# A change to a kernel

A Trainium2 kernel in raw Bass. Each change is traced through the code before it is run; then its result is given, and at the end why.

## The inputs

From the reference program:

~~~python
kernel_name = 'mk_prb_d2_jaxref_r8_c5fa6e'
~~~

The reference program's inputs, by name, type and shape:

~~~text
L0_attn_inputs: float32 [4, 1024, 128]
L0_attn_Wqkv_w: float32 [3072, 128]
L0_attn_Wqkv_b: float32 [3072]
L0_attn_Wo_w: float32 [128, 1024]
L0_attn_Wo_b: float32 [128]
L0_attn_ghost: float32 [16]
L0_ffn_w_gate: float32 [352, 128]
L0_ffn_w_up: float32 [352, 128]
L0_ffn_w_down: float32 [128, 352]
L1_attn_Wq: float32 [8, 128, 128]
L1_attn_bq: float32 [8, 128]
L1_attn_Wk: float32 [8, 128, 128]
L1_attn_bk: float32 [8, 128]
L1_attn_Wv: float32 [8, 128, 128]
L1_attn_bv: float32 [8, 128]
L1_attn_Wo: float32 [8, 128, 128]
L1_attn_bo: float32 [8, 128]
L1_attn_ln1_s: float32 [8, 128]
L1_attn_ln1_b: float32 [8, 128]
L1_attn_W1: float32 [8, 128, 512]
L1_attn_b1: float32 [8, 512]
L1_attn_W2: float32 [8, 512, 128]
L1_attn_b2: float32 [8, 128]
L1_attn_ln2_s: float32 [8, 128]
L1_attn_ln2_b: float32 [8, 128]
L1_ffn_router_w: float32 [128, 8]
L1_ffn_router_b: float32 [8]
L1_ffn_w1: float32 [8, 128, 512]
L1_ffn_b1: float32 [8, 512]
L1_ffn_w2: float32 [8, 512, 128]
L1_ffn_b2: float32 [8, 128]
~~~

## The kernel

This version passes the check below. Parts that the changes do not touch are left out, as marked.

~~~python
from contextlib import ExitStack
import concourse.bass as bass
from concourse import mybir
ALU = mybir.AluOpType
ACT = mybir.ActivationFunctionType
AX = mybir.AxisListType
F32 = mybir.dt.float32
F32R = mybir.dt.float32r
BF16 = mybir.dt.bfloat16
U32 = mybir.dt.uint32
P = 128
BATCH, SEQ, D = 4, 1024, 128
TILES = BATCH * SEQ // P
TB = SEQ // P
CH = 512
CHUNKS = BATCH * SEQ // CH
TC = CH // P
HEADS, DH = 16, 64
PAIRS = HEADS // 2
# ... lines 20 to 22 left out
LAYERS, FF, FC = 8, 512, 4
EXPERTS = 8
EPS_OUTER, EPS_LN, EPS_ATTN = 1e-5, 1e-6, 1e-6
MASKED = -1e30
UNITS_MOE = (2 * BATCH * SEQ) // CH + EXPERTS - 1
ROW = D + 4
GATE0, FIRST, X0, SECOND, GATE1 = 0, 1, 2, ROW - 2, ROW - 1
INTEGER = 1.5 * 2 ** 23
class Count:
    def __init__(self, ctx, nc, name, per_turn=0, credit=0):
        self.sem = ctx.enter_context(nc.semaphore(name))
        self.per_turn, self.credit = per_turn, credit
    def at(self, turn, n):
        return turn * self.per_turn + (n + self.credit)
def sbuf(ctx, nc, name, shape, dt=F32):
    return ctx.enter_context(nc.sbuf_tensor(name, shape, dt))
def psum(ctx, nc, name, shape, dt=F32):
    return ctx.enter_context(nc.psum_tensor(name, shape, dt))
class Chain:
    def __init__(self, eng, count, turn=0):
        self.eng, self.count, self.turn, self.n = eng, count, turn, 0
    def link(self, ins):
        self.n += 1
        ins.then_inc(self.count.sem, 1)
        self.eng.wait_ge(self.count.sem, self.count.at(self.turn, self.n))
# ... lines 48 to 51 left out
def fp4_round_trip(dve, chain, src, dst, bmax, scale, rinv, t0, t1, nb):
# ... lines 53 to 56 left out
    link = chain.link
    link(dve.tensor_reduce(bmax, blocks(src), AX.X, ALU.max, apply_absolute_value=True))
    link(dve.tensor_scalar(scale, bmax, 1.0 / 6.0, 1e-12, ALU.mult, ALU.max))
    link(dve.reciprocal(rinv, scale))
    link(dve.tensor_scalar(rinv, rinv, BELOW, None, ALU.mult))
    link(dve.tensor_tensor(blocks(t0), blocks(src), spread(rinv), ALU.mult))
    link(dve.tensor_scalar(t1.bitcast(U32), t0.bitcast(U32), EXPONENT_BITS, None, ALU.bitwise_and))
    link(dve.tensor_scalar(t1, t1, 1.0, ROUNDER, ALU.max, ALU.mult))
    link(dve.tensor_tensor(t0, t0, t1, ALU.add))
    link(dve.tensor_tensor(t0, t0, t1, ALU.subtract))
    link(dve.tensor_tensor(blocks(dst), blocks(t0), spread(scale), ALU.mult))
FP4_LINKS = 10
def make_constants(pool, k):
    pool.memset(k.ident[:], 0.0).then_inc(k.made.sem, 1)
    pool.memset(k.eps_outer[:], EPS_OUTER).then_inc(k.made.sem, 1)
# ... lines 72 to 76 left out
def make_sink(pool, k):
    pool.memset(k.sink[:], 0.0).then_inc(k.made.sem, 1)
    pool.iota(k.sink_id[:], pattern=[[CH, UNITS_MOE], [P, TC]], base=2 * BATCH * SEQ, channel_multiplier=1)        .then_inc(k.made.sem, 1)
    pool.wait_ge(k.made.sem, CONSTANTS + 3)
    for col in (FIRST, SECOND):
# ... lines 82 to 87 stand in the diff
    with ExitStack() as ctx:
        w_raw = sbuf(ctx, nc, "w_raw", [P, 3 * HEADS * DH])
        raw.w_rows = w_rows = sbuf(ctx, nc, "w_rows", [P, 6, D])
        raw.wd_rows = wd_rows = sbuf(ctx, nc, "wd_rows", [P, INNER])
        raw.bias_b = bias_b = sbuf(ctx, nc, "bias_b", [P, D])
# ... lines 93 to 99 stand in the diff
        w_max = sbuf(ctx, nc, "w_block_max", [P, 6 * D // QB])
        w_scale = sbuf(ctx, nc, "w_scale", [P, 6 * D // QB])
        w_rinv = sbuf(ctx, nc, "w_scale_inverse", [P, 6 * D // QB])
        bank = [psum(ctx, nc, f"n1_bank{i}", [P, CH]) for i in range(8)]
        GATE, DOWN = 4, 6
        def count(name):
            return Count(ctx, nc, f"n1_{name}")
        stat, aggregated, shift_links, shifted = (count(n) for n in (
            "stat", "aggregated", "shift_links", "shifted"))
        wlinks, wturned, wkept = count("weight_links"), count("weight_turned"), count("weight_kept")
        normed, turned, hi_kept, lo_kept = (count(n) for n in ("x_normed", "x_turned", "x_hi_kept", "x_lo_kept"))
        biased, w_split, const_made = count("biased"), count("qkv_weights_split"), count("attn_constants_made")
        def hold(eng, cnt, n):
            if n > 0:
                eng.wait_ge(cnt.sem, n)
        def chunk(c):
            return slice(c * CH, (c + 1) * CH)
# ... lines 117 to 121 left out
        def _(pool):
            def invert_root(b):
                at = slice(b * TB, (b + 1) * TB)
                pool.wait_ge(aggregated.sem, b + 1)
# ... lines 126 to 136 stand in the diff
            for b in range(1, BATCH):
                invert_root(b)
            make_sink(pool, k)
            pool.wait_ge(raw.loaded, 96)
            for c in range(CHUNKS):
                pool.wait_ge(normed.sem, c + 1)
                out = k.resid[:, c * TC:(c + 1) * TC, :]
                pool.tensor_tensor(out, out, bias_b[:].unsqueeze(1).broadcast_to([P, TC, D]), ALU.add)\
                    .then_inc(biased.sem, 1)
        @block.tensor
        def _(pe):
# ... lines 148 to 153 left out
            for c in range(CHUNKS):
                if c == 2:
                    turn_weights()
                pe.wait_ge(normed.sem, c + 1)
                hold(pe, lo_kept, c - 3)
                for t in range(TC):
                    ins = pe.transpose(bank[c % 4][:, t * P:(t + 1) * P], xn[:, c % 4, t, :], k.ident[:])
                ins.then_inc(turned.sem, 1)
# ... lines 162 to 166 left out
        def _(act):
            def normalise(c):
                act.wait_ge(shifted.sem, c // 2 + 1)
                hold(act, turned, c - 3)
                for t in range(TC):
                    n = c * TC + t
                    ins = act.activation(xn[:, c % 4, t, :], k.resid[:, n, :], ACT.Identity,
                                         bias=raw.shift[:, n:n + 1], scale=k.rstd[:, n:n + 1])
                ins.then_inc(normed.sem, 1)
            def keep_hi(c):
                act.wait_ge(turned.sem, c + 1)
                act.activation(k.x_hi[:, chunk(c)], bank[c % 4][:], ACT.Copy).then_inc(hi_kept.sem, 1)
# ... lines 179 to 185 left out
            act.activation(raw.w_hi[:], w_raw[:], ACT.Copy).then_inc(w_split.sem, 1)
# ... lines 187 to 195 left out
        def _(dve):
            def statistics(b):
                dve.wait_ge(raw.x_loaded[b], 16)
                for t in range(b * TB, (b + 1) * TB):
                    dve.bn_stats(stats[:, t, :], k.resid[:, t, :]).then_inc(stat.sem, 1)
                dve.wait_ge(stat.sem, (b + 1) * TB)
                for t in range(b * TB, (b + 1) * TB):
                    ins = dve.bn_aggr(k.mv[:, t, :], stats[:, t, :])
                ins.then_inc(aggregated.sem, 1)
# ... lines 205 to 208 left out
            def low_half(c):
                dve.wait_ge(hi_kept.sem, c + 1)
                dve.tensor_tensor(k.x_lo[:, chunk(c)], bank[c % 4][:], k.x_hi[:, chunk(c)].bitcast(F32),
                                  ALU.subtract).then_inc(lo_kept.sem, 1)
# ... lines 213 to 228 left out
TURNS = BATCH * PAIRS
# ... lines 230 to 232 left out
def attention_constants(pool, nc, raw, made):
# ... lines 234 to 248 left out
    for j in range(2):
        for part, at in ((slice(0, P), 64 * j - 64), (slice(0, DH), 64 * j)):
# ... lines 251 to 261 left out
class Slots:
    def __init__(self, ctx, nc):
        self.free = [Count(ctx, nc, f"work_free{s}") for s in range(2)]
        self.place, self.filled = {}, [0, 0]
        turn = 0
        for t in range(-1, TURNS + 1):
# ... lines 268 to 274 left out
        slot, before = self.place[fill]
        if before:
            pe.wait_ge(self.free[slot].sem, before)
    def wait_done(self, pe, *fill):
        slot, before = self.place[fill]
        pe.wait_ge(self.free[slot].sem, before + 1)
    def release(self, ins, *fill):
        ins.then_inc(self.free[self.place[fill][0]].sem, 1)
def lives(t):
# ... lines 284 to 289 stand in the diff
        [("rows", t, 10)] * lives(t) + [("rows", t, 11)] * lives(t)
        + [("qk", n, 0), ("qk", n, 1)] * lives(n),
        [("rows", n, 0), ("rows", n, 1)] * lives(n) + [("neg", t, 1)] * lives(t) + [("den", t - 1, 1)] * lives(t - 1),
        [("rows", n, 2), ("rows", n, 3)] * lives(n) + [("ffn_x", n)] * lives(n)
        + [("out", t - 1, 1)] * second(t - 1),
        [("rows", n, 4), ("rows", n, 5)] * lives(n) + [("den", t, 0)] * lives(t)
        + [("ffn_up", n)] * lives(n) + [("v", n, 0)] * (lives(n) and n % 2 == 0),
        [("rows", n, 6), ("rows", n, 7)] * lives(n) + [("neg", n, 0)] * lives(n)
        + [("ffn_h", t)] * lives(t) + [("v", n, 1)] * (lives(n) and n % 2 == 0),
        [("rows", n, 8), ("rows", n, 9)] * lives(n) + [("ffn_down", t)] * lives(t) + [("out", t, 0)] * second(t),
    ]
    return [fill for step in steps for fill in step]
def attention(nc, k, raw, x):
    with ExitStack() as ctx:
# ... lines 304 to 308 left out
        v_sb = sbuf(ctx, nc, "v_sb", [P, 2, TB, 2 * P])
# ... lines 310 to 320 left out
        slots = Slots(ctx, nc)
        fin = sbuf(ctx, nc, "ffn_x_raw", [P, 2, D])
        fx = sbuf(ctx, nc, "ffn_x", [P, D])
# ... lines 324 to 332 left out
        def count(name, per):
            return Count(ctx, nc, name, per)
# ... lines 335 to 339 left out
        turned = count("neg_turned", 2)
# ... lines 341 to 364 left out
        def hold(eng, cnt, n):
            if n > 0:
                eng.wait_ge(cnt.sem, n)
# ... lines 368 to 381 left out
        def _(sp):
# ... lines 383 to 388 left out
            sp.dma_start(k.sorted_rows.rearrange("(u p t) c -> p u (t c)", t=TC, p=P),
                         flat(k.sink).unsqueeze(1).broadcast_to([P, UNITS_MOE, TC * ROW]))              .then_inc(k.rows_cleared, 16)
# ... lines 391 to 393 left out
        def _(pe):
            def project(n, halved):
# ... lines 396 to 398 left out
                for which in range(2):
# ... lines 400 to 403 left out
                    pe.matmul(to, w_lo[:, w], k.x_hi[:, x], start=False, stop=True).then_inc(projected.sem, 1)
            def rows(n, r):
# ... lines 406 to 408 left out
                slots.wait_free(pe, "rows", n, r)
# ... lines 410 to 463 left out
            def turn_neg(t, g):
                slots.wait_free(pe, "neg", t, g)
                pe.wait_ge(steps.sem, steps.at(t, 2 + 3 * g))
                pe.transpose(work[:, slots.at("neg", t, g), 0, 0:P], raw.neg_cols[:, g, :].bitcast(F32), k.ident[:])\
                  .then_inc(turned.sem, 1)
# ... lines 469 to 561 left out
        def _(act):
            def keep_high(n, halved):
                p, par = n // 8 * 2 + n % 2, n % 2
                for which, to in enumerate((q_hi, k_hi)):
                    act.wait_ge(projected.sem, projected.at(n, 2 * halved + which + 1))
                    act.activation(to[:, par, halved * CH:(halved + 1) * CH],
                                   work[:, slots.at("qk", n, halved), which, :], ACT.Identity,
                                   bias=bqk[:, which * PAIRS + p:which * PAIRS + p + 1]).then_inc(hi_out.sem, 1)
# ... lines 570 to 580 left out
            def copy_av(t, g):
# ... lines 582 to 584 left out
                act.activation(av_raw[:, g, :], av[:], ACT.Copy).then_inc(av_out.sem, 1)
            def invert(t, g):
# ... lines 587 to 590 left out
                slots.release(act.activation(rden[:], work[:, slots.at("den", t, g), 0, :], ACT.Ln,
                                             bias=ghost[:, p:p + 1]), "den", t, g)
                slots.wait_done(act, "den", t, g)
                act.activation(rden[:], rden[:], ACT.Exp, scale=-1.0).then_inc(inverted.sem, 1)
            def ffn_normalise(m):
# ... lines 596 to 598 left out
                act.activation(fx[:], fin[:, m % 2, :], ACT.Identity, bias=raw.shift[:, m:m + 1],
                               scale=k.rstd[:, m:m + 1]).then_inc(x_normed.sem, 1)
# ... lines 601 to 609 left out
            def ffn_sigmoid(m):
                act.wait_ge(clamped.sem, m + 1)
                act.activation(sig[:], sig[:], ACT.Exp, scale=-1.0).then_inc(sig_made.sem, 1)
                act.wait_ge(sig_made.sem, sig_made.at(m, 1))
                act.activation(sig[:], sig[:], ACT.Ln, bias=raw.ones[:, 0:1]).then_inc(sig_made.sem, 1)
                act.wait_ge(sig_made.sem, sig_made.at(m, 2))
                act.activation(sig[:], sig[:], ACT.Exp, scale=-1.0).then_inc(sig_made.sem, 1)
# ... lines 617 to 659 left out
        def _(dve):
# ... lines 661 to 668 left out
            def split_neg(n, g):
                chain = Chain(dve, steps, n)
                chain.n = 2 * g
                cols = raw.neg_cols[:, g, :].rearrange("p (h a) -> p h a", h=2)
                slots.wait_done(dve, "rows", n, 3 if g == 0 else 11)
                if g:
                    slots.wait_done(dve, "rows", n, 10)
# ... lines 676 to 679 left out
            def spread_neg(t, g):
                dve.wait_ge(turned.sem, turned.at(t, g + 1))
# ... lines 682 to 714 left out
            def block_scales(chain, src, top, scale, rinv, ready):
# ... lines 716 to 719 left out
                dve.tensor_scalar(rinv[:], rinv[:], BELOW, None, ALU.mult).then_inc(chain.count.sem, 1)
# ... lines 721 to 727 left out
            def ffn_binades_x(m):
                dve.wait_ge(x_pool.sem, x_pool.at(m, 1))
                hold(dve, x_turned, m)
                binades(Chain(dve, x_binade, m), fx_t[0][:], fx_t[1][:]).then_inc(x_binade.sem, 1)
# ... lines 732 to 739 left out
            def ffn_binades_h(m):
                dve.wait_ge(h_div.sem, m + 1)
                hold(dve, h_turned, m)
                binades(Chain(dve, h_links, m), fh_t[0][:], fh_t[1][:]).then_inc(h_links.sem, 1)
            def ffn_round_h(m):
                chain = Chain(dve, h_links, m)
# ... lines 746 to 756 left out
            for t in range(-1, TURNS + 1):
# ... lines 758 to 772 left out
                for step in range(2, 6):
# ... lines 774 to 780 left out
                    if step == 2 and lives(t - 1):
# ... lines 782 to 793 left out
                        ffn_binades_h(t)
                    if step == 3 and now:
                        ffn_round_h(t)
                    if step == 4 and then:
# ... lines 798 to 803 stand in the diff
                g, j, c0 = unit(u)
                n = t * UNITS + u
                pool.wait_ge(exped.sem, 2 * n + 2)
                if diagonal(u):
# ... lines 808 to 824 left out
            def ffn_divide_x(m):
                pool.wait_ge(x_scaled.sem, x_scaled.at(m, 4))
                hold(pool, x_pool, x_pool.at(m, 0))
                pool.tensor_tensor(blocks(fx_t[0][:]), blocks(fx[:]), spread(fx_rinv[:]), ALU.mult)\
                    .then_inc(x_pool.sem, 1)
            def ffn_round_x(m):
# ... lines 831 to 835 left out
                pool.tensor_tensor(blocks(fx_t[1][:]), blocks(fx_t[0][:]), spread(fx_scale[:]), ALU.mult)\
                    .then_inc(x_pool.sem, 1)
            def ffn_gate(m):
                pool.wait_ge(clamped.sem, m + 1)
                pool.tensor_tensor(gu[:, 0, :], gu[:, 0, :], gu[:, 1, :], ALU.mult).then_inc(h_made.sem, 1)
            def ffn_h(m):
                pool.wait_ge(sig_made.sem, sig_made.at(m, 3))
                pool.wait_ge(h_made.sem, h_made.at(m, 1))
                pool.tensor_tensor(fh, gu[:, 0, :], sig[:], ALU.mult).then_inc(h_made.sem, 1)
            def ffn_divide_h(m):
                pool.wait_ge(h_scaled.sem, h_scaled.at(m, 4))
                hold(pool, hq_done, m)
                pool.tensor_tensor(blocks(fh_t[0][:]), blocks(fh), spread(fh_rinv[:]), ALU.mult)\
                    .then_inc(h_div.sem, 1)
            def ffn_scale_back_h(m):
                pool.wait_ge(h_links.sem, h_links.at(m, 4))
                pool.tensor_tensor(blocks(fh_t[1][:]), blocks(fh_t[0][:]), spread(fh_scale[:]), ALU.mult)\
                    .then_inc(hq_done.sem, 1)
            ffn_divide_x(0)
            for t in range(-1, TURNS):
                for u in range(UNITS):
                    if lives(t):
                        total(t, u)
                    if u == 0 and lives(t):
                        ffn_h(t)
                    if u == 1 and lives(t + 1):
                        ffn_round_x(t + 1)
                    if u == 4 and lives(t):
                        ffn_divide_h(t)
                    if u == 7 and lives(t):
                        ffn_scale_back_h(t)
                    if u == 9 and lives(t + 1):
# ... lines 868 to 879 stand in the diff
        logits = sbuf(ctx, nc, "logits", [P, TILES, EXPERTS])
        best = sbuf(ctx, nc, "best", [P, TILES, 8])
        which = sbuf(ctx, nc, "which", [P, TILES, 8], U32)
        whichf = sbuf(ctx, nc, "which_f", [P, TILES, 2])
        number = sbuf(ctx, nc, "expert_number", [P, EXPERTS])
        unit_at = sbuf(ctx, nc, "unit_number", [P, UNITS_MOE])
        token = sbuf(ctx, nc, "token_number", [P, TILES], U32)
        earlier = sbuf(ctx, nc, "earlier_rows", [P, P], BF16)
        ones = sbuf(ctx, nc, "count_ones", [P, P], BF16)
        gap = sbuf(ctx, nc, "gap", [P, TILES])
        second = sbuf(ctx, nc, "second", [P, TILES])
        hit = [sbuf(ctx, nc, f"hit{i}", [P, TILES, EXPERTS]) for i in range(2)]
        both = sbuf(ctx, nc, "hit_both", [P, TILES + 1, EXPERTS], BF16)
        ntile = sbuf(ctx, nc, "expert_units", [P, EXPERTS])
        run = [sbuf(ctx, nc, f"unit_run{i}", [P, 4 + EXPERTS]) for i in range(2)]
        first = sbuf(ctx, nc, "first_unit", [P, EXPERTS])
        place = sbuf(ctx, nc, "place", [P, TILES, EXPERTS])
        slot = sbuf(ctx, nc, "slot_f", [P, 2, TILES])
        ended = sbuf(ctx, nc, "units_ended", [P, UNITS_MOE, EXPERTS])
        owner = sbuf(ctx, nc, "unit_owner", [P, UNITS_MOE])
        bank = [psum(ctx, nc, f"route_bank{i}", [P, CH]) for i in range(8)]
        XT, LT, LB, RANK = 0, 2, 4, 6
# ... lines 902 to 915 stand in the diff
        def chunk(c):
            return slice(c * CH, (c + 1) * CH)
        block = ctx.enter_context(nc.Block())
        @block.sync
        def _(sp):
            sp.dma_start(rw[:], router_w).then_inc(loaded.sem, 16)
            sp.dma_start(rbias[:], router_b.rearrange("(e a) -> e a", a=1)).then_inc(loaded.sem, 16)
# ... lines 923 to 951 stand in the diff
            pool.memset(both[:, TILES, :], 0.0).then_inc(made.sem, 1)
            for i in range(2):
                pool.memset(run[i][:], 0.0).then_inc(made.sem, 1)
            pool.iota(token[:], pattern=[[P, TILES]], base=0, channel_multiplier=1).then_inc(made.sem, 1)
            pool.wait_ge(made.sem, MADE + 5)
            pool.tensor_copy(k.rows[:, :, FIRST], token[:]).then_inc(made.sem, 1)
            pool.wait_ge(made.sem, MADE + 6)
# ... lines 959 to 972 stand in the diff
                ins.then_inc(turned.sem, 1)
            def turn_logits(c):
                pe.wait_ge(log_out.sem, c + 1)
                hold(pe, log_kept, c - 1)
                for t in range(TC):
                    ins = pe.transpose(bank[LB + c % 2][:, t * EXPERTS:(t + 1) * EXPERTS],
                                       logT[:, c % 2, t * P:(t + 1) * P], k.ident[0:EXPERTS, 0:EXPERTS])
                ins.then_inc(log_turned.sem, 1)
            pe.wait_ge(loaded.sem, 32)
            turn_x(0)
# ... lines 983 to 989 stand in the diff
                if c:
                    turn_logits(c - 1)
            turn_logits(CHUNKS - 1)
            rank = bank[RANK][:, 0:(TILES + 1) * EXPERTS].rearrange("p (t e) -> p t e", e=EXPERTS)
            pe.wait_ge(made.sem, MADE + 5)
            pe.wait_ge(links.sem, 4)
            pe.matmul(rank, earlier[:], both[:], start=True, stop=False)
            for t in range(TILES):
                rest = TILES - t
                ins = pe.matmul(rank[:, t + 1:, :], ones[:],
                                both[:, t:t + 1, :].broadcast_to([P, rest, EXPERTS]),
                                start=False, stop=(t == TILES - 1))
            ins.then_inc(ranked.sem, 1)
# ... lines 1003 to 1018 stand in the diff
                act.activation(logT[:, c % 2, :], bank[LT + c % 2][0:EXPERTS, :], ACT.Identity, bias=rbias[:])\
                   .then_inc(log_out.sem, 1)
            act.preload_act_table_set("natural_log_exp_and_others")
            act.wait_ge(loaded.sem, 32)
            for c in range(CHUNKS):
                normalise(c)
                if c:
                    keep(c - 1)
                if c > 1:
                    bias(c - 2)
            keep(CHUNKS - 1)
            bias(CHUNKS - 2)
            bias(CHUNKS - 1)
            act.wait_ge(links.sem, 5)
# ... lines 1033 to 1045 stand in the diff
                   .then_inc(log_kept.sem, 1)
                dve.wait_ge(log_kept.sem, c + 1)
                for t in range(c * TC, (c + 1) * TC):
                    dve.max(best[:, t, :], logits[:, t, :]).then_inc(found.sem, 1)
                dve.wait_ge(found.sem, (c + 1) * TC)
# ... lines 1051 to 1059 stand in the diff
            shape = [P, TILES, EXPERTS]
            dve.wait_ge(indexed.sem, CHUNKS)
            dve.wait_ge(made.sem, MADE + 7)
            link(dve.tensor_copy(whichf[:], which[:, :, 0:2]))
# ... lines 1064 to 1066 left out
            link(dve.tensor_tensor(both[:, 0:TILES, :], hit[0][:], hit[1][:], ALU.add))
# ... lines 1068 to 1070 left out
            link(dve.reciprocal(k.rows[:, :, GATE0], gap[:]))
            link(dve.tensor_tensor(k.rows[:, :, GATE1], second[:], k.rows[:, :, GATE0], ALU.mult))
            rank = bank[RANK][:, 0:(TILES + 1) * EXPERTS].rearrange("p (t e) -> p t e", e=EXPERTS)
            dve.wait_ge(ranked.sem, 1)
            link(dve.tensor_scalar(ntile[:], rank[:, TILES, :], 1.0 / CH, (CH - 1) / CH - 0.5 + 0.25 / CH,
                                   ALU.mult, ALU.add))
# ... lines 1077 to 1082 left out
            link(dve.scalar_tensor_tensor(out=place[:], in0=first[:].unsqueeze(1).broadcast_to(shape),
                                          scalar=float(CH), in1=rank[:, 0:TILES, :], op0=ALU.mult, op1=ALU.add))
            for i in range(2):
                link(dve.tensor_tensor(hit[i][:], hit[i][:], place[:], ALU.mult))
                link(dve.tensor_reduce(slot[:, i, :], hit[i][:], AX.X, ALU.add))
            for i in range(2):
                link(dve.tensor_scalar(k.slot_at[:, i, :], slot[:, i, :], float(ROW), float(X0 * i), ALU.mult, ALU.add))
            wide = [P, UNITS_MOE, EXPERTS]
# ... lines 1091 to 1112 left out
        sem = self.loaded[u].sem
# ... lines 1114 to 1122 left out
def linear_layers(nc, k, weights, prefetch, then):
    with ExitStack() as ctx:
# ... lines 1125 to 1128 left out
        power = sbuf(ctx, nc, "l_power", [P, TC])
# ... lines 1130 to 1151 left out
        stats = [sbuf(ctx, nc, f"l_stats{s}", [P, 2, TC, 6]) for s in range(2)]
        mv = [sbuf(ctx, nc, f"l_mv{s}", [P, 2, TC, 2]) for s in range(2)]
        var = [sbuf(ctx, nc, f"l_var{s}", [P, 2, TC]) for s in range(2)]
        rstd = [sbuf(ctx, nc, f"l_rstd{s}", [P, 2, TC]) for s in range(2)]
        bank = [psum(ctx, nc, f"l_bank{i}", [P, CH]) for i in range(8)]
        N = 2 * CHUNKS
        TURNS = LAYERS // 2
        DEPTH = CHUNKS
        def count(name, per=N):
            return Count(ctx, nc, f"l_{name}", per)
# ... lines 1162 to 1171 left out
        add = [count(f"added{s}") for s in range(2)]
# ... lines 1173 to 1226 left out
        def _(pool):
            pool.memset(eps_attn[:], EPS_ATTN).then_inc(consts.sem, 1)
            pool.memset(power[:], -0.5).then_inc(consts.sem, 1)
# ... lines 1230 to 1245 left out
            def inverse_root(o, s, m):
                if o.runs(m):
# ... lines 1248 to 1254 left out
                    pool.tensor_tensor(rstd[s][:, r, :], var[s][:, r, :], power[:], ALU.pow).then_inc(rs[s].sem, 1)
            def slot(o):
                inverse_root(o, 0, o.n - 2)
                m = o.n - 5
                if o.runs(m):
                    o.wait(out[1], m)
                    pool.sem_inc(k.passed, 1)
                    pool.tensor_copy(k.x_hi[:, cols(m)], k.state[:, cols(m)]).then_inc(s_h.sem, 1)
# ... lines 1263 to 1279 left out
                if o.runs(m):
# ... lines 1281 to 1283 left out
                    pool.tensor_scalar(q[:, m % CHUNKS, :], yk[:, m % 2, :], less[:, b:b + 1], ratio[:, b:b + 1],
                                       ALU.mult, ALU.add).then_inc(v_d.sem, 1)
# ... lines 1286 to 1371 left out
        def _(act):
            def slot(o):
# ... lines 1374 to 1391 left out
                if o.runs(m):
# ... lines 1393 to 1397 left out
                    act.activation(yk[:, m % 2, :], q[:, m % CHUNKS, :], ACT.Ln, bias=eps_attn[:],
                                   scale=tot[:, 0, b:b + 1]).then_inc(ln_a.sem, 1)
                exp(K, ek)
                if o.runs(m):
                    o.wait(ln_a, m)
                    act.activation(yk[:, m % 2, :], yk[:, m % 2, :], ACT.Exp, scale=-1.0).then_inc(y_a.sem, 1)
# ... lines 1404 to 1411 left out
                if o.runs(m):
                    o.wait(t_b[1], m)
                    act.activation(k.state[:, cols(m)], bank[SHORT][:], ACT.Identity,
                                   bias=one(m, B2N), scale=one(m, S2)).then_inc(out[1].sem, 1)
# ... lines 1416 to 1426 left out
                if o.runs(m):
# ... lines 1428 to 1430 left out
                    act.activation(x1[:, m % 2, :], bank[SHORT][:], ACT.Identity,
                                   bias=one(m, B1N), scale=one(m, S1)).then_inc(out[0].sem, 1)
# ... lines 1433 to 1436 left out
        def _(dve):
            def statistics(o, s, b_, m):
                if o.runs(m):
                    r = m % 2
                    o.wait(t_a[s], m)
                    for t in range(TC):
                        dve.bn_stats(stats[s][:, r, t, :], b_[:, t * P:(t + 1) * P]).then_inc(st[s].sem, 1)
                    o.wait(st[s], m, TC, TC)
                    dve.sem_inc(k.passed, 1)
                    for t in range(TC):
                        ins = dve.bn_aggr(mv[s][:, r, t, :], stats[s][:, r, t, :])
                    ins.then_inc(ag[s].sem, 1)
            def normalise(o, s, b_, m):
                if o.runs(m):
                    r = m % 2
                    o.wait(rs[s], m)
                    o.wait(t_b[s], m - 2)
                    for t in range(TC):
                        at = slice(t * P, t * P + P)
                        ins = dve.tensor_scalar(xhat[s][:, r, at], b_[:, at], mv[s][:, r, t, 0:1],
                                                rstd[s][:, r, t:t + 1], ALU.subtract, ALU.mult)
                    ins.then_inc(nm[s].sem, 1)
            def slot(o):
# ... lines 1460 to 1481 left out
                if o.runs(m) and m % 2:
# ... lines 1483 to 1486 left out
                    chain = Chain(dve, tiny, o.turn)
# ... lines 1488 to 1525 left out
class ExpertWeights:
    RING = 3
    COLUMN_RING = 6
# ... lines 1529 to 1533 left out
        self.rows = [sbuf(ctx, nc, f"e_rows{r}", [P, TC, ROW]) for r in range(self.RING)]
# ... lines 1535 to 1553 left out
def scatter_rows(pool, k, n):
    t, i = n // 2, n % 2
    part = slice(X0 * i, X0 * i + X0 + D)
    pool.indirect_dma_start(k.sorted_rows.rearrange("s (c a) -> (s c) a", a=1),
                            bass.IndirectOffsetOnAxis(ap=k.slot_at[:, i, t:t + 1], axis=0),
                            k.rows[:, t, part], None).then_inc(k.scattered, 16)
SCATTERS = 2 * TILES
def experts(nc, k, weights, out):
    CB1, CB2 = 0, FC
    N = UNITS_MOE
    with ExitStack() as ctx:
# ... lines 1565 to 1581 left out
        bank = [psum(ctx, nc, f"e_bank{i}", [P, CH]) for i in range(8)]
        XT, UP, DOWN, OUT = 0, 1, 5, 6
        BASE = (7, 1, 2, 3, 4)
        def count(name):
            return Count(ctx, nc, f"e_{name}")
# ... lines 1587 to 1589 left out
        x_turned, x_hi, x_lo, noted = (count(n) for n in ("x_turned", "x_high", "x_low", "rows_noted"))
# ... lines 1591 to 1595 left out
        def hold(eng, cnt, n):
            if n > 0:
                eng.wait_ge(cnt.sem, n)
# ... lines 1599 to 1617 left out
        def _(sp):
# ... lines 1619 to 1631 left out
            for c in range(CHUNKS):
                sp.wait_ge(based.sem, CHUNKS + 2 * (c + 1))
                sp.dma_start(out[c * CH:(c + 1) * CH, :].rearrange("(t p) d -> p t d", p=P),
                             k.resid[:, c * TC:(c + 1) * TC, :]).then_inc(stored.sem, 16)
# ... lines 1636 to 1646 left out
        def _(pe):
# ... lines 1648 to 1654 left out
            def up(u, parts):
                r = u % 2
                pe.wait_ge(w_low.sem, w1_by(u))
                pe.wait_ge(x_hi.sem, u + 1)
# ... lines 1659 to 1701 left out
        def _(act):
            def gelus(u, parts):
                r = u % 2
                weights.wait(act, u)
                for f in parts:
                    act.wait_ge(f1.sem, u * FC + f + 1)
                    hold(act, halved, 2 * ((u - 2) * FC + f + 1))
                    act.activation(h[:, r, f, :], bank[UP + f][:], ACT.Gelu,
                                   bias=col[u % weights.COLUMN_RING][:, CB1 + f:CB1 + f + 1]).then_inc(hg.sem, 1)
            def scale_rows(u):
# ... lines 1712 to 1714 left out
                for t in range(TC):
                    ins = act.activation(ys[:, u % 2, t, :], bank[OUT][:, t * P:(t + 1) * P], ACT.Identity,
                                         scale=gate[:, u, t:t + 1])
                ins.then_inc(scaled.sem, 1)
            def high_half(u):
                act.wait_ge(x_turned.sem, u + 1)
                hold(act, f1, (u - 1) * FC)
                act.activation(xs_hi[:, u % 2, :], bank[XT][:], ACT.Copy).then_inc(x_hi.sem, 1)
            def split_w1(u):
                weights.wait(act, u)
                hold(act, f1, (u - 1) * FC)
                act.activation(w1_hi[u % 2][:], w1_raw[u % 3][:], ACT.Copy).then_inc(w_high.sem, 1)
            def split_w2(u):
                weights.wait(act, u)
                hold(act, f2, u - 1)
                act.activation(w2_hi[u % 2][:], w2_raw[u % 3][:], ACT.Copy).then_inc(w_high.sem, 1)
            def bias(u):
# ... lines 1732 to 1752 left out
        def _(dve):
            def halves(u, parts):
                r = u % 2
                hold(dve, f2, u - 1)
                for f in parts:
                    dve.wait_ge(hg.sem, u * FC + f + 1)
                    dve.tensor_copy(h_hi[:, r, f, :], h[:, r, f, :]).then_inc(halved.sem, 1)
                    dve.wait_ge(halved.sem, 2 * (u * FC + f) + 1)
                    dve.tensor_tensor(h_lo[:, r, f, :], h[:, r, f, :], h_hi[:, r, f, :].bitcast(F32),
                                      ALU.subtract).then_inc(halved.sem, 1)
            def low_half(u):
                dve.wait_ge(x_hi.sem, u + 1)
                dve.tensor_tensor(xs_lo[:, u % 2, :], bank[XT][:], xs_hi[:, u % 2, :].bitcast(F32), ALU.subtract)\
                   .then_inc(x_lo.sem, 1)
# ... lines 1767 to 1785 left out
            for s in SLOTS:
                if here(s + 2):
                    split_w1(s + 2)
                if here(s + 1):
                    halves(s + 1, (0, 1))
                if here(s + 2):
                    low_half(s + 2)
                if here(s + 1):
                    halves(s + 1, (2, 3))
# ... lines 1795 to 1798 left out
            for c in range(CHUNKS):
                dve.wait_ge(x_turned.sem, N + c + 1)
                r = flat(k.resid[:, c * TC:(c + 1) * TC, :])
                dve.tensor_tensor(r, r, bank[BASE[c % 5]][:], ALU.add).then_inc(based.sem, 1)
            for c in range(CHUNKS):
                r = flat(k.resid[:, c * TC:(c + 1) * TC, :])
                both = slice(c * CH, (c + 1) * CH)
# ... lines 1806 to 1812 left out
def program(nc, x, wqkv, bqk, bv, wo, wo_bias, ghost, w_gate, w_up, w_down,
            l_wqkv, l_wo, l_w1, l_w2, l_columns, router_w, router_b, e_w1, e_w2, e_columns, out):
    with ExitStack() as ctx:
        k = Kept()
        k.passed = ctx.enter_context(nc.semaphore("waits_passed"))
        k.made = Count(ctx, nc, "constants_made")
        k.ident = sbuf(ctx, nc, "ident", [P, P])
        k.identb = sbuf(ctx, nc, "identb", [P, P], BF16)
        k.eps_outer = sbuf(ctx, nc, "eps_outer", [P, 1])
# ... lines 1822 to 1827 stand in the diff
        k.sink_id = sbuf(ctx, nc, "sink_id", [P, UNITS_MOE, TC], U32)
        k.sink_row = sbuf(ctx, nc, "sink_row", [P, UNITS_MOE, TC])
        k.rows_cleared = ctx.enter_context(nc.semaphore("rows_cleared"))
        k.scattered = ctx.enter_context(nc.semaphore("rows_scattered"))
        k.sorted_rows = nc.dram_tensor("sorted_rows", [UNITS_MOE * CH, ROW], F32, kind="Internal").ap()
        k.parts = nc.dram_tensor("parts", [2 * BATCH * SEQ + UNITS_MOE * CH, D], F32, kind="Internal").ap()
# ... lines 1834 to 1838 left out
        k.state = sbuf(ctx, nc, "state", [P, BATCH * SEQ])
        k.rows = sbuf(ctx, nc, "rows", [P, TILES, ROW])
        k.slot_at = sbuf(ctx, nc, "slot_at", [P, 2, TILES], U32)
        k.unit_expert = sbuf(ctx, nc, "unit_expert", [P, UNITS_MOE], U32)
# ... lines 1843 to 1857 left out
def first_buffers(ctx, nc):
    raw = Kept()
    raw.shift = sbuf(ctx, nc, "n1_shift", [P, TILES])
# ... lines 1861 to 1876 left out
    raw.x_loaded = [ctx.enter_context(nc.semaphore(f"x_loaded{b}")) for b in range(BATCH)]
# ... lines 1878 to 1928 left out
~~~

## The check

Each version is built for the chip and then run in the instruction-level simulator with its race detector on. The run must end, and the outputs must be finite and agree with the reference within bounds. A version can fail by a data race, a semaphore race, a deadlock, NaN or inf, wrong values, a read of memory that it has not written, or a refusal by the build. The simulator fills memory that was never written with NaN and refuses most reads of bytes that still belong to an earlier tile.

## Change 1, to the kernel above

~~~diff
--- before.py
+++ after.py
@@ -82,6 +82,22 @@
         pool.tensor_copy(k.sink[:, :, col], k.sink_id[:, UNITS_MOE - 1, :]).then_inc(k.made.sem, 1)
     pool.tensor_copy(k.sink_row[:], k.sink_id[:]).then_inc(k.made.sem, 1)
 CONSTANTS = 5
+def statistics_of_batch(dve, k, b):
+    for t in range(b * TB, (b + 1) * TB):
+        dve.bn_stats(k.stats[:, t % TB, :], k.resid[:, t, :]).then_inc(k.stat.sem, 1)
+    dve.wait_ge(k.stat.sem, (b + 1) * TB)
+    for t in range(b * TB, (b + 1) * TB):
+        ins = dve.bn_aggr(k.mv[:, t, :], k.stats[:, t % TB, :])
+    ins.then_inc(k.aggregated.sem, 1)
+def invert_root_of_batch(pool, k, b):
+    at = slice(b * TB, (b + 1) * TB)
+    pool.wait_ge(k.aggregated.sem, b + 1)
+    chain = Chain(pool, k.shift_links)
+    chain.n = 3 * b
+    chain.link(pool.tensor_scalar(k.var[:], k.mv[:, at, 1], EPS_OUTER, None, ALU.add))
+    chain.link(pool.tensor_tensor(k.rstd[:, at], k.var[:], k.power[:], ALU.pow))
+    chain.link(pool.tensor_tensor(k.shift[:, at], k.mv[:, at, 0], k.rstd[:, at], ALU.mult))
+    pool.tensor_scalar(k.shift[:, at], k.shift[:, at], -1.0, None, ALU.mult).then_inc(k.shifted.sem, 1)
 def flat(t):
     return t.rearrange("p t d -> p (t d)")
 def first_norm(nc, k, raw, sources):
@@ -93,7 +109,6 @@
         wq_rows = sbuf(ctx, nc, "wq_rows", [P, 6, D])
         wdq_rows = sbuf(ctx, nc, "wdq_rows", [P, INNER])
         stats = sbuf(ctx, nc, "n1_stats", [P, TILES, 6])
-        power = sbuf(ctx, nc, "n1_power", [P, TB])
         var = sbuf(ctx, nc, "n1_var", [P, TB])
         xn = sbuf(ctx, nc, "n1_x", [P, 4, TC, D])
         w_t = [sbuf(ctx, nc, f"w_fp4_tmp{i}", [P, 6 * D]) for i in range(2)]
@@ -126,11 +141,11 @@
                 chain = Chain(pool, shift_links)
                 chain.n = 3 * b
                 chain.link(pool.tensor_scalar(var[:], k.mv[:, at, 1], EPS_OUTER, None, ALU.add))
-                chain.link(pool.tensor_tensor(k.rstd[:, at], var[:], power[:], ALU.pow))
+                chain.link(pool.tensor_tensor(k.rstd[:, at], var[:], k.power[:], ALU.pow))
                 chain.link(pool.tensor_tensor(raw.shift[:, at], k.mv[:, at, 0], k.rstd[:, at], ALU.mult))
                 pool.tensor_scalar(raw.shift[:, at], raw.shift[:, at], -1.0, None, ALU.mult).then_inc(shifted.sem, 1)
             make_constants(pool, k)
-            pool.memset(power[:], -0.5).then_inc(k.made.sem, 1)
+            pool.memset(k.power[:], -0.5).then_inc(k.made.sem, 1)
             pool.wait_ge(k.made.sem, CONSTANTS + 1)
             invert_root(0)
             attention_constants(pool, nc, raw, const_made)
@@ -284,6 +299,8 @@
     return 0 <= t < TURNS
 def second(t):
     return lives(t) and t % 2 == 1
+def final(t):
+    return lives(t) and t >= TURNS - 6 and t % 2 == 0
 def fills(t):
     n = t + 1
     steps = [
@@ -798,6 +815,9 @@
                         ffn_clamp(n)
                     if step == 5 and lives(t + 2):
                         ffn_scale_x(t + 2)
+                    if step == 4 and final(t):
+                        slots.wait_done(dve, "out", t - 1, 1)
+                        statistics_of_batch(dve, k, t % 8 // 2 - 1)
         @block.gpsimd
         def _(pool):
             def total(t, u):
@@ -868,12 +888,10 @@
                         ffn_gate(t + 1)
                     if u == 11 and lives(t + 2):
                         ffn_divide_x(t + 2)
+                    if u == 11 and final(t):
+                        invert_root_of_batch(pool, k, t % 8 // 2 - 1)
 def second_norm_and_routing(nc, k, router_w, router_b, prefetch):
     with ExitStack() as ctx:
-        stats = sbuf(ctx, nc, "n2_stats", [P, TILES, 6])
-        power = sbuf(ctx, nc, "n2_power", [P, TB])
-        var = sbuf(ctx, nc, "n2_var", [P, TB])
-        shift = sbuf(ctx, nc, "n2_shift", [P, TILES])
         rw = sbuf(ctx, nc, "router_w_sb", [P, EXPERTS])
         rbias = sbuf(ctx, nc, "router_b_sb", [EXPERTS, 1])
         logT = sbuf(ctx, nc, "logits_t", [EXPERTS, 2, CH])
@@ -902,14 +920,12 @@
         def count(name):
             return Count(ctx, nc, f"r_{name}")
         loaded, made = count("loaded"), count("made")
-        stat, aggregated, shift_links, shifted = (count(n) for n in (
-            "stat", "aggregated", "shift_links", "shifted"))
-        normed, turned, kept = count("normed"), count("turned"), count("state_kept")
+        normed, turned, kept = [count(f"normed{i}") for i in range(2)], count("turned"), count("state_kept")
         logit, log_out, log_turned, log_kept = (count(n) for n in (
             "logits_ready", "logits_biased", "logits_turned", "logits_kept"))
         found, indexed, links, exped, ranked = (count(n) for n in (
             "best_found", "best_indexed", "links", "second_exped", "ranked"))
-        MADE = 3 + EXPERTS + UNITS_MOE
+        MADE = 2 + EXPERTS + UNITS_MOE
         def hold(eng, cnt, n):
             if n > 0:
                 eng.wait_ge(cnt.sem, n)
@@ -923,29 +939,19 @@
             prefetch(sp)
         @block.gpsimd
         def _(pool):
-            def invert_root(b):
-                at = slice(b * TB, (b + 1) * TB)
-                pool.wait_ge(aggregated.sem, b + 1)
-                chain = Chain(pool, shift_links)
-                chain.n = 3 * b
-                chain.link(pool.tensor_scalar(var[:], k.mv[:, at, 1], EPS_OUTER, None, ALU.add))
-                chain.link(pool.tensor_tensor(k.rstd[:, at], var[:], power[:], ALU.pow))
-                chain.link(pool.tensor_tensor(shift[:, at], k.mv[:, at, 0], k.rstd[:, at], ALU.mult))
-                pool.tensor_scalar(shift[:, at], shift[:, at], -1.0, None, ALU.mult).then_inc(shifted.sem, 1)
-            def low_half(c):
-                pool.wait_ge(kept.sem, 2 * c + 2)
+            def halves(c):
+                pool.wait_ge(kept.sem, c + 1)
+                pool.tensor_copy(k.x_hi[:, chunk(c)], k.state[:, chunk(c)]).then_inc(made.sem, 1)
+                pool.wait_ge(made.sem, MADE + 7 + c)
                 pool.tensor_tensor(k.x_lo[:, chunk(c)], k.state[:, chunk(c)], k.x_hi[:, chunk(c)].bitcast(F32),
                                    ALU.subtract)
-            pool.memset(power[:], -0.5).then_inc(made.sem, 1)
-            pool.wait_ge(made.sem, 1)
-            invert_root(0)
             pool.memset(earlier[:], 1.0).then_inc(made.sem, 1)
             pool.memset(ones[:], 1.0).then_inc(made.sem, 1)
             for e in range(EXPERTS):
                 pool.memset(number[:, e:e + 1], float(e)).then_inc(made.sem, 1)
             for u in range(UNITS_MOE):
                 pool.memset(unit_at[:, u:u + 1], float(u)).then_inc(made.sem, 1)
-            invert_root(1)
+            invert_root_of_batch(pool, k, BATCH - 1)
             pool.wait_ge(made.sem, MADE)
             pool.affine_select(out=earlier[:], in_=earlier[:], compare_op=ALU.is_ge, fill=0.0, base=-1,
                                pattern=[[1, P]], channel_multiplier=-1).then_inc(made.sem, 1)
@@ -959,14 +965,13 @@
             pool.tensor_scalar(k.rows[:, :, SECOND], k.rows[:, :, FIRST], float(BATCH * SEQ), None, ALU.add)\
                 .then_inc(made.sem, 1)
             for c in range(CHUNKS):
-                low_half(c)
-                if c in (0, 2):
-                    invert_root(c // 2 + 2)
+                halves(c)
         @block.tensor
         def _(pe):
             def turn_x(c):
-                pe.wait_ge(normed.sem, c + 1)
-                hold(pe, kept, 2 * (c - 1))
+                for by in normed:
+                    pe.wait_ge(by.sem, c + 1)
+                hold(pe, kept, c - 1)
                 for t in range(TC):
                     ins = pe.transpose(bank[XT + c % 2][:, t * P:(t + 1) * P], k.rows[:, c * TC + t, X0:X0 + D],
                                        k.ident[:])
@@ -983,7 +988,7 @@
             for c in range(CHUNKS):
                 if c + 1 < CHUNKS:
                     turn_x(c + 1)
-                pe.wait_ge(kept.sem, 2 * c + 1)
+                pe.wait_ge(kept.sem, c + 1)
                 hold(pe, log_out, c - 1)
                 pe.matmul(bank[LT + c % 2][0:EXPERTS, :], rw[:], k.state[:, chunk(c)], start=True, stop=True)\
                   .then_inc(logit.sem, 1)
@@ -1003,16 +1008,15 @@
         @block.scalar
         def _(act):
             def normalise(c):
-                act.wait_ge(shifted.sem, c // 2 + 1)
-                for t in range(TC):
+                act.wait_ge(k.shifted.sem, c // 2 + 1)
+                for t in range(2):
                     n = c * TC + t
                     ins = act.activation(k.rows[:, n, X0:X0 + D], k.resid[:, n, :], ACT.Identity,
-                                         bias=shift[:, n:n + 1], scale=k.rstd[:, n:n + 1])
-                ins.then_inc(normed.sem, 1)
+                                         bias=k.shift[:, n:n + 1], scale=k.rstd[:, n:n + 1])
+                ins.then_inc(normed[0].sem, 1)
             def keep(c):
                 act.wait_ge(turned.sem, c + 1)
                 act.activation(k.state[:, chunk(c)], bank[XT + c % 2][:], ACT.Copy).then_inc(kept.sem, 1)
-                act.activation(k.x_hi[:, chunk(c)], bank[XT + c % 2][:], ACT.Copy).then_inc(kept.sem, 1)
             def bias(c):
                 act.wait_ge(logit.sem, c + 1)
                 hold(act, log_turned, c - 1)
@@ -1033,13 +1037,13 @@
             act.activation(second[:], gap[:], ACT.Exp).then_inc(exped.sem, 1)
         @block.vector
         def _(dve):
-            def statistics(b):
-                for t in range(b * TB, (b + 1) * TB):
-                    dve.bn_stats(stats[:, t, :], k.resid[:, t, :]).then_inc(stat.sem, 1)
-                dve.wait_ge(stat.sem, (b + 1) * TB)
-                for t in range(b * TB, (b + 1) * TB):
-                    ins = dve.bn_aggr(k.mv[:, t, :], stats[:, t, :])
-                ins.then_inc(aggregated.sem, 1)
+            def normalise(c):
+                dve.wait_ge(k.shifted.sem, c // 2 + 1)
+                for t in range(2, TC):
+                    n = c * TC + t
+                    ins = dve.tensor_scalar(k.rows[:, n, X0:X0 + D], k.resid[:, n, :], k.rstd[:, n:n + 1],
+                                            k.shift[:, n:n + 1], ALU.mult, ALU.add)
+                ins.then_inc(normed[1].sem, 1)
             def best_two(c):
                 dve.wait_ge(log_turned.sem, c + 1)
                 dve.tensor_copy(flat(logits[:, c * TC:(c + 1) * TC, :]), bank[LB + c % 2][:, 0:TC * EXPERTS])\
@@ -1051,9 +1055,13 @@
                 for t in range(c * TC, (c + 1) * TC):
                     ins = dve.max_index(which[:, t, :], best[:, t, :], logits[:, t, :])
                 ins.then_inc(indexed.sem, 1)
-            for b in range(BATCH):
-                statistics(b)
+            normalise(0)
+            normalise(1)
+            statistics_of_batch(dve, k, BATCH - 1)
+            normalise(2)
             for c in range(CHUNKS):
+                if c + 3 < CHUNKS:
+                    normalise(c + 3)
                 best_two(c)
             chain = Chain(dve, links)
             link = chain.link
@@ -1822,6 +1830,12 @@
         k.resid = sbuf(ctx, nc, "resid", [P, TILES, D])
         k.mv = sbuf(ctx, nc, "mean_var", [P, TILES, 2])
         k.rstd = sbuf(ctx, nc, "rstd", [P, TILES])
+        k.shift = sbuf(ctx, nc, "second_shift", [P, TILES])
+        k.stats = sbuf(ctx, nc, "second_stats", [P, TB, 6])
+        k.var = sbuf(ctx, nc, "second_var", [P, TB])
+        k.power = sbuf(ctx, nc, "power", [P, TB])
+        k.stat, k.aggregated, k.shift_links, k.shifted = (Count(ctx, nc, f"r_{n}") for n in (
+            "stat", "aggregated", "shift_links", "shifted"))
         k.x_hi = sbuf(ctx, nc, "x_hi", [P, BATCH * SEQ], F32R)
         k.x_lo = sbuf(ctx, nc, "x_lo", [P, BATCH * SEQ], F32R)
         k.sink = sbuf(ctx, nc, "sink", [P, TC, ROW])
~~~

### Trace

1. The hunks in order.
 - H1 adds `statistics_of_batch` (k.stats, k.mv, k.stat, k.aggregated) and `invert_root_of_batch` (k.var, k.power, k.rstd, k.shift, k.shift_links, k.shifted).
 - H2 and H3 drop first_norm's `power`; `k.power` takes its memset and its read.
 - H4 adds `final(t)`.
 - H5 and H6 call the helpers in attention, on the vector and gpsimd queues.
 - H7 drops four routing buffers.
 - H8 drops four semaphores, makes `normed` a pair and sets MADE to `2 + EXPERTS + UNITS_MOE`.
 - H9 and H10 replace `low_half` by `halves`, which writes k.x_hi on gpsimd, and move the inversion of batch 3.
 - H11 and H12 change the PE waits on `normed` and `kept`.
 - H13 cuts ScalarE to two tiles per chunk and one `kept` increment.
 - H14 and H15 give VectorE a `normalise` for the other two tiles.
 - H16 allocates the k.* buffers and counts.

2. New names and space. k.shift is 128 B, k.stats 8·6·4 = 192 B, k.var and k.power 32 B each per partition, so growth is tiny. k.power is written by `pool.memset(k.power[:], -0.5).then_inc(k.made.sem, 1)`, and `pool.wait_ge(k.made.sem, CONSTANTS + 1)` stands before `invert_root(0)`. The later helpers run on the same engine, after that wait. The count is unchanged by the rename, so `CONSTANTS + 3` in `make_sink` still fits.

3. Which turns does `final` pick? TURNS = 4·8 = 32, so t = 26, 28, 30. `t % 8 // 2 - 1` gives 2//2-1 = 0, 4//2-1 = 1, 6//2-1 = 2. From `p = n // 8 * 2 + n % 2`, pairs 6 and 7 belong to turns 24 to 31, two turns per batch: batch 0 ends with turn 25, batch 1 with 27, batch 2 with 29. Waiting on ("out", t-1, 1) at 26, 28 and 30 therefore names the last output of the right batch. The FFN walks tile m at turn m, so tiles 0–23 are behind it by turn 26.

4. Does the new VectorE wait in step 4 block on something VectorE does later? In `fills(t)` the out fill stands in the third list, and `("rows", n, 4), ("rows", n, 5)`, then `("ffn_up", n)` follow. There are two slots, so its slot must be free before ffn_up is filled, and `ffn_clamp(n)` at step 4 consumes ffn_up (its body is left out). The new wait stands after that clamp, so it adds no cycle. The half g = 0 was filled in the turn before; PE has refilled both slots since, so its release precedes the g = 1 product.

5. Gpsimd at u = 11 of turn 30 waits `k.aggregated` ≥ 3, made by VectorE at step 4 of that turn. Gpsimd already waits at u = 9 for `clamped` of t + 1 in `ffn_gate(t + 1)`, from VectorE's step 4, and VectorE needs only the wait of step 4 above in addition. No cycle appears.

6. Counts of the helpers: k.stat reaches 8, 16, 24, then 32 in routing, matching `(b + 1) * TB`. `chain.n = 3 * b` gives links 1–3, 4–6, 7–9, 10–12. k.stats is reused by `t % TB`: between the readers of batch b and the writer of batch b+1, whole turns apart or across the two blocks, VectorE waits on its own later increments in `Chain.link`. ScalarE's FFN reads of k.rstd at turn m ≥ 26 touch columns ≥ 26, while the inversions write columns 0–23.

7. Routing waits. ScalarE does tiles 0–1 of each chunk and VectorE tiles 2–3; `turn_x` waits on both counts at c + 1. With one `kept` per chunk, `turn_x(c)` needs chunk c-2 out of bank XT + c%2, and `hold(pe, kept, c - 1)` asks exactly that. The logit matmul waits c + 1. `tensor_scalar` with two fp32 [P, 1] scalars, `k.rstd` then `k.shift`, MULT then ADD, computes x·r + shift, as ScalarE does.

8. Deadlock in the VectorE loop? best_two(c) needs turn_logits(c), issued after turn_x(c+2). Before best_two(0) VectorE has done chunks 0–3; before best_two(c) chunks up to c+3. normalise(6) needs shifted 4, from gpsimd's `invert_root_of_batch(pool, k, BATCH - 1)`, fed by VectorE's early `statistics_of_batch(dve, k, BATCH - 1)`. At the end, chunk 7 is done at c = 4. This closes.

9. `made` counted by hand. The memsets give 2 (earlier, ones) + 8 + UNITS_MOE. UNITS_MOE = 8192/512 + 7 = 23, so 33 = MADE. Then affine_select: MADE+1. `both` memset: +2. Two `run` memsets: +4. `token` iota: +5, which matches `pool.wait_ge(made.sem, MADE + 5)`. The FIRST copy: +6, matching the next wait. The SECOND tensor_scalar: +7, matching VectorE's `dve.wait_ge(made.sem, MADE + 7)`.

10. `halves(0)`: the copy into `k.x_hi[:, chunk(0)]` raises `made` to MADE+8 when it completes. The wait after it is `pool.wait_ge(made.sem, MADE + 7 + c)` = MADE+7, already met by the SECOND tensor_scalar before the copy has finished. The subtract then reads `k.x_hi[:, chunk(c)].bitcast(F32)`. For c = 3 the copy gives MADE+11 and the wait asks MADE+10, met by copy 2. For c = 7 they are MADE+15 and MADE+14. Each wait is one short, on every trip.

11. Is the read ordered some other way? Both instructions are gpsimd's, and the only other wait in `halves` is `kept`, which concerns ScalarE. The Trainium skill's GPSIMD page says completion gates what waits on the instruction's semaphore and does not hold back the next Pool instruction. Its stale case concerns partitions of a different core, and here each core reads its own partitions, so hardware might survive. That page gives no semaphore-level order for the pair, however. The kernel puts a wait on every such pair: `Chain.link`, and `h_made` between `ffn_gate` and `ffn_h`. The detector therefore has a write and a read of the same x_hi bytes with nothing between them.

12. Is it a semaphore race instead? All increments of `made` come from gpsimd in order and the waits are ≥, so the value is definite; it just covers the wrong instruction. The build sees legal operands: SBUF on gpsimd, F32 to F32R copy, as the later `pool.tensor_copy(k.x_hi[:, cols(m)], k.state[:, cols(m)])` already does.

13. Weighing: space, deadlock, batch indices and bank reuse all close. One fault stands, present on every schedule: the off-by-one wait in `halves`, first met at c = 0, leaving the x_hi write and its read by the subtract unordered. The forecast is a data race on k.x_hi. What uncertainty remains is whether same-engine gpsimd order counts as an order.

Verdict before the run: it fails with a data race (chance of passing: 9 in 100).

### Result

The version failed with a data race.

~~~text
RaceCondition: Single-core race (core 0)
READ(x_hi) without proper synchronization with prior op WRITE(x_hi) which is Pool instruction #983, but this READ is only synchronized with Pool instructions through #982.
Prior Instruction I-20536 :  PL TensorCopy wait:S[r_state_kept]>=1 out=[dt.float32r@x_hi_set:[[4096, 128], [1, 512]]] in=[dt.float32@state_set:[[4096, 128], [1, 512]]]  update:S[r_made]++1
Current Instruction I-20538 :  PL TensorTensor wait:S[r_made]>=40 out=[dt.float32r@x_lo_set:[[4096, 128], [1, 512]]] in=[dt.float32@state_set:[[4096, 128], [1, 512]], dt.float32@x_hi_set:[[4096, 128], [1, 512]]] op=AluOpType.subtract 
~~~

## Trying a fix

Step 10 found it: the message's `S[r_made]>=40` is `MADE + 7 + c` with MADE = 33 and c = 0, while the copy, Pool #983, brings the count to 41. The wait therefore covers #982 only. It has to count the copy on every trip; no other printed `made` wait is short.

~~~diff
--- before.py
+++ after.py
@@ -943,5 +943,5 @@
                 pool.wait_ge(kept.sem, c + 1)
                 pool.tensor_copy(k.x_hi[:, chunk(c)], k.state[:, chunk(c)]).then_inc(made.sem, 1)
-                pool.wait_ge(made.sem, MADE + 7 + c)
+                pool.wait_ge(made.sem, MADE + 8 + c)
                 pool.tensor_tensor(k.x_lo[:, chunk(c)], k.state[:, chunk(c)], k.x_hi[:, chunk(c)].bitcast(F32),
                                    ALU.subtract)
~~~

The copy of chunk c is increment MADE + 8 + c, so the wait now covers exactly it, from 41 at c = 0 to 48 at c = 7, the final count. No wait asks more than is delivered, so no deadlock comes with it, and no space is added. VectorE's wait at MADE + 7 is untouched. The run had already passed attention; what remains is a second fault later in routing that this one hid, which the printed waits do not suggest. Chance of passing: 90 in 100.

The patched version passed the check.

The pass confirms that a wait counting each copy's own increment is enough, and it shows no second fault behind the first; the patched version was not run on a chip. The patch cures the fault with the one order that was missing. It gives up only the chance for the subtract to be issued before its own copy completes, and keeps the whole change.

## Why change 1 failed

The deciding rule, that a read after a write on one Pool queue needs synchronization covering the write, comes from the message. In the passing kernel the subtract waited `kept.sem, 2 * c + 2` for ScalarE's write.

Chip harm is unclear. Both operands start at partition 0, so each core rereads its own partitions. The Trainium skill's GPSIMD page reports stale reads across cores, which is another case.

The trace in hindsight. The forecast was right. Step 10 decided it: "MADE+7, already met by the SECOND tensor_scalar", on the count of step 9. Step 1 is false in its numbering: "H16 allocates the k.* buffers" and "H8 drops four semaphores" count 16 hunks, where the diff prints 14, these being the 14th and the 7th. The recounts of steps 3, 6, 7, 8 and 10 hold. Step 4 rests on the left-out body of `ffn_clamp`, and the "every such pair" of step 11 on left-out Pool code. The failing result settles the doubt left in step 13: Pool's own queue order does not count as order for the checker. The patched version's pass agrees with the rest of the weighing in step 13.

To carry over. When a wait has to cover a producer whose increments share a running count made in order, recount that it asks at least the value after the producer's own increment, and no more than can be delivered before it, on the first trip and the last. This holds also where producer and consumer stand on one Pool queue.
